# A change to a kernel

A Trainium2 kernel in raw Bass. Each change is traced through the code before it is run; then its result is given, and at the end why.

## The inputs

From the reference program:

~~~python
kernel_name = 'mk_adj_ffn_d1_adj_r2_4d13cf'
~~~

The reference program's inputs, by name, type and shape:

~~~text
x: float32 [16, 512, 128]
adj: float32 [512, 512]
L0_gnn_alpha_train: float32 [512]
L0_gnn_w: float32 [128, 128]
L0_gnn_d: float32 [128]
L0_gnn_fc_in_w: float32 [128, 128]
L0_gnn_fc_in_b: float32 [128]
L0_ffn_router_w: float32 [8, 128]
L0_ffn_w1: float32 [8, 341, 128]
L0_ffn_w2: float32 [8, 128, 341]
L0_ffn_w3: float32 [8, 341, 128]
~~~

## The kernel

This version passes the check below. Parts that the changes do not touch are left out, as marked.

~~~python
from contextlib import ExitStack
from math import comb
import numpy as np
import concourse.bass as bass
from concourse import mybir
F32 = mybir.dt.float32
F16 = mybir.dt.float16
U32 = mybir.dt.uint32
I32 = mybir.dt.int32
ALU = mybir.AluOpType
ACT = mybir.ActivationFunctionType
AX = mybir.AxisListType.X
P = 128
D = 128
N = 512
NC = N // P
NB = 16
TOKENS = NB * N
# ... lines 19 to 21 left out
GB = 4
NG = NB // GB
GT = GB * NC
E = 8
HID = 341
HC = 3
SLOT = 256
CAP = TOKENS + SLOT
DUMMY = E * CAP
ROWS = DUMMY + SLOT
NTILES = (2 * TOKENS + E * (SLOT - 1)) // SLOT
NTAB = 80
UNROLL = 8
NY = 4
FIRST = 16
ROW = D + 1 + E
MOVED = 16 * 2 * GB
assert MOVED == 16 * E
# ... lines 40 to 44 left out
def p2(n):
    return float(2.0 ** n)
C_ID, C_IOM, C_EB, C_TOK, C_SCAN, C_BIN, C_TILE, C_ONE, C_END = np.cumsum(
    [0, P, E, E, GT, P, 9, NTAB, E]).tolist()
def shape_constants():
# ... lines 50 to 53 left out
    tt = np.arange(GT)
    c[:, C_TOK:C_TOK + GT] = ((tt % GB) * NC + tt // GB)[None] * P + np.arange(P)[:, None]
    c[:, C_SCAN:C_SCAN + P] = (np.arange(P) % GT != 0)[None]
# ... lines 57 to 63 left out
    pad = np.zeros((SLOT, ROW), np.uint32)
    pad[:, D] = TOKENS + np.arange(SLOT)
    return c, h, pad
def wait_apart(eng, sem, value, tiny):
    eng.wait_ge(sem, value)
    tiny()
class Steps:
    def __init__(self, eng, sem, index, per):
        self.eng, self.sem, self.base, self.per, self.n = eng, sem, index * per, per, 0
    def done(self, ins):
        self.n += 1
        return ins.then_inc(self.sem, 1)
    def wait(self):
        self.eng.wait_ge(self.sem, self.base + self.n)
    def wait_apart(self, tiny):
        wait_apart(self.eng, self.sem, self.base + self.n, tiny)
    def end(self):
        assert self.n == self.per, (self.n, self.per)
def gnn_moe_kernel(nc, x, adj, adj_t, alpha, w_t, d, fc_w, fc_b, router_t, w1_t, w3_t, w2_t, c32, c16, pad, out):
    with ExitStack() as ctx:
        def sb(name, shape, dt):
            return ctx.enter_context(nc.sbuf_tensor(name, shape, dt))
        def sem(name):
            return ctx.enter_context(nc.semaphore(name))
        slots = nc.dram_tensor("slots", (ROWS, ROW), U32, kind="Internal").ap()
        k32 = sb("k32", [P, C_END], F32)
        k16 = sb("k16", [P, 3 * P], F16)
        ident16, tri16, ones16 = k16[:, 0:P], k16[:, P:2 * P], k16[:, 2 * P:3 * P]
        ident32 = k32[:, C_ID:C_ID + P]
        X = sb("X", [P, (NB + 2) * NC, D], F32)
# ... lines 94 to 96 left out
        B = sb("B", [P, 3, 2, NC, N], F16)
        sigc = sb("sigc", [P, NC], F32)
        alfc = sb("alfc", [P, NC], F32)
        G16 = sb("G16", [P, 2, 3, 3, D], F16)
        W1 = sb("W1", [P, 2, E, HC * P], F16)
        W3 = sb("W3", [P, 2, E, HC * P], F16)
        W2 = sb("W2", [P, 2, E, HC, D], F16)
        wr32 = sb("wr32", [P, E], F32)
        wr16 = sb("wr16", [P, 2, E], F16)
# ... lines 106 to 112 stand in the diff
        Uf = sb("Uf", [P, 2, GB * D], F32)
        U = sb("U", [P, 2, NC, GB * D], F16)
        stats = sb("stats", [P, 2, NC, 6], F32)
        mv = sb("mv", [P, 2, NC, 2], F32)
        var = sb("var", [P, 2, NC], F32)
# ... lines 118 to 122 left out
        stats2 = sb("stats2", [P, NC, NC, 6], F32)
        mv2 = sb("mv2", [P, NC, NC, 2], F32)
        var2 = sb("var2", [P, NC, NC], F32)
        rstd2 = sb("rstd2", [P, NC, NC], F32)
        xn2 = sb("xn2", [P, 2, NC, D], F32)
# ... lines 128 to 135 stand in the diff
        u16 = sb("u16", [P, 2, NC, 9], F16)
        bt = sb("bt", [P, 9], F32)
        btT = sb("btT", [9, D], F32)
        bcol = sb("bcol", [P, 1], F32)
        dcol = sb("dcol", [P, 2], F32)
        mx = sb("mx", [P, GT], F32)
        dl = sb("dl", [P, GT, E], F32)
        ex = sb("ex", [P, GT, E], F32)
        ssum = sb("ssum", [P, GT], F32)
        key = sb("key", [P, GT, E], F32)
        first = sb("first", [P, GT], F32)
        oh = sb("oh", [P, 2, GT, E], F32)
        rest = sb("rest", [P, GT, E], F32)
        m2 = sb("m2", [P, GT], F32)
        den = sb("den", [P, GT], F32)
        rden = sb("rden", [P, GT], F32)
        M16 = sb("M16", [P, E, GT], F16)
        incl = sb("incl", [P, E, GT], F32)
        pos = sb("pos", [P, E, GT], F32)
# ... lines 155 to 160 stand in the diff
        cnt = sb("cnt", [P, 4, E], F32)
        cnti = sb("cnti", [P, 2, E], I32)
        padrow = sb("padrow", [P, E], I32)
        z1w = Z1[:].rearrange("p k b d -> p (k b d)")
        uw = U[:].rearrange("p h k n -> p (h k n)").bitcast(F32)
        Gf = z1w[:, 0:9 * D].rearrange("p (r i d) -> p r i d", r=3, i=3)
        sig = z1w[:, 9 * D:9 * D + N]
# ... lines 168 to 170 left out
        ut = xn2[0:9].rearrange("p a k d -> p (a k d)")[:, 0:N]
        ind = stage[:, 0:3 * NTAB * E].rearrange("p (a t e) -> p a t e", a=3, t=NTAB)
        tabf = stage[:, 3 * NTAB * E:3 * NTAB * E + 6 * NTAB].rearrange("p (a t) -> p a t", a=6)
        tabi = stage[:, 3 * NTAB * E + 6 * NTAB:3 * NTAB * E + (10 + NY) * NTAB].bitcast(I32).rearrange("p (a t) -> p a t", a=4 + NY)
        Bw = B[:].rearrange("p a b k n -> p (a b k n)")
        at = [0]
        def carve(words16, dt, pattern, **k):
            a = Bw[:, at[0]:at[0] + words16]
            at[0] += words16
            if dt != F16:
                a = a.bitcast(dt)
            return a.rearrange(pattern, **k)
        XS = carve(UNROLL * 2 * 2 * ROW, U32, "p (r a w) -> p r a w", r=UNROLL, a=2)
        XSh, XSf = XS.bitcast(F16), XS.bitcast(F32)
        XTf = carve(2 * 2 * SLOT, F16, "p (r h s) -> p r h s", r=2, h=2)
        sil = carve(2 * 2 * HC * SLOT, F32, "p (r c s) -> p r c s", r=2, c=HC)
        hf = xn2[:].rearrange("p a k d -> p (a k d)")[:, 0:HC * SLOT].rearrange("p (c s) -> p c s", c=HC)
        Hh = carve(2 * 2 * HC * SLOT, F16, "p (r h c s) -> p r h c s", r=2, h=2, c=HC)
        Y = xn[:].rearrange("p q (r a) d -> p (q r) a d", a=2)
        assert at[0] <= 3 * 2 * NC * N
        ps = ctx.enter_context(nc.psum_tensor("ps", [P, 8, 512], F32))
        psT = ps[:, 0, :].bitcast(F16).rearrange("p (h n) -> p h n", h=2)
        psR = ps[:, 7, :]
        S = {}
        def s(name):
# ... lines 196 to 203 stand in the diff
            def step(t, u):
                if not isinstance(t, int) or t + 2 < NTILES:
                    early(t + 2, (u + 2) % UNROLL)
                if not isinstance(t, int) or t + 1 < NTILES:
                    front(t + 1, (u + 1) % UNROLL)
# ... lines 209 to 215 left out
            with eng.Fori(UNROLL, whole * UNROLL, UNROLL) as t0:
# ... lines 217 to 222 left out
        def _(sp):
            sp.dma_start(k32[:], c32).then_inc(s("in_w"), 16)
            sp.dma_start(wt, w_t).then_inc(s("in_w"), 16)
            sp.dma_start(dcol[:, 0:1], d).then_inc(s("in_w"), 16)
            sp.dma_start(fcw, fc_w).then_inc(s("in_w"), 16)
            sp.dma_start(bcol[:], fc_b).then_inc(s("in_w"), 16)
            sp.dma_start(alf, alpha.to_broadcast([P, N])).then_inc(s("in_a"), 16)
            sp.dma_start(adjT, adj_t.rearrange("(k p) n -> p k n", p=P)).then_inc(s("in_a"), 16)
            sp.dma_start(X[:, 0:GT, :], x_rows[:, 0:GT, :]).then_inc(s("in_x"), 16)
            sp.dma_start(adjN, adj.rearrange("(k p) n -> p k n", p=P)).then_inc(s("in_n"), 16)
            with nc.allow_non_contiguous_dma(reason="512 numbers"):
                sp.dma_start(alfc[:], alpha.rearrange("a (k p) -> p (a k)", p=P)).then_inc(s("in_n"), 16)
            sp.dma_start(k16[:], c16).then_inc(s("pad_st"), 16)
            sp.dma_start(wr32[:], router_t).then_inc(s("in_c"), 16)
            for g in range(1, NG):
                sp.wait_ge(s("in_x"), 16 * g)
                sp.dma_start(X[:, g * GT:(g + 1) * GT, :], x_rows[:, g * GT:(g + 1) * GT, :]).then_inc(s("in_x"), 16)
            sp.wait_ge(s("a_split"), 2)
            sp.dma_start(stage[:, 0:E * HID], w1_t).then_inc(s("in_f"), 16)
            sp.wait_ge(s("f_split"), 1)
            sp.dma_start(stage[:, 0:E * HID], w3_t).then_inc(s("in_f"), 16)
            sp.wait_ge(s("f_split"), 2)
            for c in range(HC):
                n = min(P, HID - c * P)
                sp.dma_start(stage[0:n, c * E * D:(c + 1) * E * D], w2_t[c * P:c * P + n, :]).then_inc(s("in_f"), 16)
            with sp.Fori(0, NG) as g:
# ... lines 249 to 266 stand in the diff
            with sp.Fori(1, NTILES // UNROLL) as i:
                for u in range(UNROLL):
                    load_tile(bass.ds(i * UNROLL + u, 1), u, FIRST + 32 * (UNROLL // NY * (i - 1) + u // NY + 1))
            for t in range(NTILES // UNROLL * UNROLL, NTILES):
                load_tile(slice(t, t + 1), t % UNROLL, FIRST + 32 * ((t - UNROLL) // NY + 1))
            for n in range(NY):
                sp.wait_ge(s(f"added{n}"), FIRST + 32 * ((NTILES + NY - 1 - n) // NY))
        @block.gpsimd
        def _(pool):
            tiny = lambda: nc.gpsimd.tensor_tensor(spare[:, 2:3], mhalf[:, 0:1], mhalf[:, 0:1], ALU.add).then_inc(s("tick"), 1)
            nc.gpsimd.memset(mhalf[:], -0.5).then_inc(s("mhalf"), 1)
            nc.gpsimd.memset(Uf[:, 0, :], 0.0).then_inc(s("zero_out"), 1)
            nc.gpsimd.memset(X[:, NB * NC:, :], 0.0).then_inc(s("zero_x"), 1)
            nc.gpsimd.memset(W1[:, :, :, HID:], 0.0)
            nc.gpsimd.memset(W3[:, :, :, HID:], 0.0)
            nc.gpsimd.memset(W2[:, :, :, HC - 1, :], 0.0).then_inc(s("zero_w"), 1)
            nc.gpsimd.memset(uall[:, :, 0:1], p2(SU)).then_inc(s("u0"), 1)
# ... lines 284 to 291 stand in the diff
                nc.gpsimd.tensor_tensor(rstd[:, q], var[:, q], mhalf[:], ALU.pow).then_inc(s("pow1"), 1)
                pool.wait_ge(s("pow1"), b + 1)
                nc.gpsimd.tensor_tensor(shift[:, q], negm[:, q], rstd[:, q], ALU.mult).then_inc(s("rstd"), 1)
            def ln1_lo(b, q):
                pool.wait_ge(s("xn_hi"), b + 1)
# ... lines 297 to 308 stand in the diff
                pool.wait_ge(s("pow2"), NC * g + q + 1)
                nc.gpsimd.tensor_tensor(shift2[:, q], negm2[:, q], rstd2[:, q], ALU.mult).then_inc(s("rstd2"), 1)
            def bias_add(b):
                pool.wait_ge(s("xn_ready"), b + 1)
                nc.gpsimd.tensor_tensor(X[:, bass.ds(b * NC, NC), :], X[:, bass.ds(b * NC, NC), :], biasf[:],
                                        ALU.add).then_inc(s("x_bias"), 1)
# ... lines 315 to 318 left out
            def body(g, tail, moves):
                if moves:
                    route(g - 2)
                for j in range(GB):
                    b = g * GB + j
# ... lines 324 to 360 stand in the diff
                before = [pool.value_load(tabi[0:1, 3 + n, col], min_val=FIRST, max_val=32 * NTAB) for n in range(NY)]
                for n in range(NY):
                    pool.wait_ge(s(f"added{n}"), before[n])
                pool.wait_ge(s("tick"), NG + t)
                wait_apart(pool, s("y_ready"), t + 1, tiny)
                for a in range(2):
                    nc.gpsimd.indirect_dma_start(
                        out=out, out_offset=bass.IndirectOffsetOnAxis(ap=XS[:, u, a, D:D + 1], axis=0),
                        in_=Y[:, u % NY, a, :], in_offset=None, compute_op=ALU.add).then_inc(s(f"added{u % NY}"), 16)
            with pool.Fori(0, NTILES // UNROLL) as i:
                for u in range(UNROLL):
                    add_tile(i * UNROLL + u, u, bass.ds(i * UNROLL + u, 1))
# ... lines 373 to 375 left out
        def _(act):
            copy = lambda o, i, sc=1.0: nc.scalar.activation(o, i, ACT.Copy, scale=sc)
# ... lines 378 to 381 left out
            def ln1_norm(b, q):
                act.wait_ge(s("rstd"), b + 1)
                for c in range(NC):
                    row = X[:, b * NC + c, :] if isinstance(b, int) else X[:, bass.ds(b * NC + c, 1), :].rearrange("p a d -> p (a d)")
                    ins = nc.scalar.activation(xn[:, q, c], row, ACT.Identity, scale=rstd[:, q, c:c + 1], bias=shift[:, q, c:c + 1])
                ins.then_inc(s("xn_ready"), 1)
            def ln1_hi(b, q):
                act.wait_ge(s("xn_ready"), b + 1)
                copy(Xh[:, q, 0], xn[:, q]).then_inc(s("xn_hi"), 1)
# ... lines 391 to 393 left out
            copy(B[:, 0, 0], adjT).then_inc(s("a_hi"), 1)
            act.wait_ge(s("a_full"), 2)
            copy(An[:, 0], adjN).then_inc(s("a_hi"), 1)
            for j in (1, 2):
                for i in range(NC):
                    act.wait_ge(s("pow_done"), (j - 1) * NC + i + 1)
                    copy(B[:, j, 0, i], ps[:, 4 + i, :], p2(SA[j + 1] - SA[1] - SA[j])).then_inc(s("pow_hi"), 1)
            def xt_evac(b, q):
                act.wait_ge(s("xt_done"), b + 1)
                copy(XT[:, q], psT).then_inc(s("xt_ready"), 1)
            def v_hi(b, q, r):
                act.wait_ge(s("v_done"), 2 * b + r + 1)
                copy(V[:, q, 0, r], ps[:, 1 + r, :], p2(SV[r + 1] - SA[r + 1])).then_inc(s("v_hi"), 1)
            def z_hi(b, j, cs):
                for c in cs:
                    act.wait_ge(s("z_done"), NC * b + c + 1)
                    z = ps[:, 3 + c % 2, 0:3 * D]
                    copy(Z2[:, 0, c, j, :], z[:, 0:D], p2(-SZ))
                    copy(Z1[:, c, j, :], z[:, D:2 * D], p2(-SZ)).then_inc(s("z_hi"), 1)
            def u_hi(g):
                for i in range(NC):
                    act.wait_ge(s("u_full"), NC * g + i + 1)
                    copy(U[:, 0, i], Uf[:, i % 2]).then_inc(s("u_hi"), 1)
            def ln2_norm(g, q):
                rows = X[:, bass.ds(g * GT, GT), :].rearrange("p (b k) d -> p b k d", k=NC)[:, :, q, :]
# ... lines 419 to 421 left out
                for c in range(GB):
                    ins = nc.scalar.activation(xn2[:, q % 2, c], rows[:, c, :], ACT.Identity, scale=rstd2[:, q, c:c + 1],
                                               bias=shift2[:, q, c:c + 1])
                ins.then_inc(s("xn2_ready"), 1)
            def ln2_hi(g, q, moved):
# ... lines 427 to 433 stand in the diff
            def expo(g):
                act.wait_ge(s("dl_ready"), g + 1)
                nc.scalar.activation(ex[:], dl[:], ACT.Exp, scale=p2(-SW)).then_inc(s("ex_ready"), 1)
            def weights(k):
                if k < 2:
                    act.wait_ge(s("in_f"), 16 * (k + 1))
                    src = stage[:, 0:E * HID].rearrange("p (e h) -> p e h", e=E)
                    copy((W1, W3)[k][:, 0, :, 0:HID], src, p2(SW)).then_inc(s("f_hi"), 1)
                else:
                    act.wait_ge(s("in_f"), 16 * (2 + HC))
                    act.wait_ge(s("zero_w"), 1)
                    for c in range(HC):
                        n = min(P, HID - c * P)
                        src = stage[0:n, c * E * D:(c + 1) * E * D].rearrange("p (e d) -> p e d", e=E)
                        ins = copy(W2[0:n, 0, :, c, :], src, p2(SW))
                    ins.then_inc(s("f_hi"), 1)
            def body(g, tail, moved):
                for j in range(GB):
                    b = g * GB + j
# ... lines 453 to 459 left out
                    if tail and j == 2:
                        ln2_hi(g - 1, 2, moved)
# ... lines 462 to 474 left out
                    if tail and j == 1:
                        ln2_norm(g - 1, 0)
                        ln2_hi(g - 1, 0, moved)
                        ln2_norm(g - 1, 1)
                        ln2_hi(g - 1, 1, moved)
                    if tail and j == 2:
                        rt_evac(g - 1, 0)
                        rt_evac(g - 1, 1)
                        ln2_hi(g - 1, 3, moved)
                    if not tail and j < 3:
                        weights(j)
                z_hi(g * GB + 3, 3, range(NC))
            body(0, False, False)
            body(1, True, False)
            with act.Fori(2, NG) as g:
                body(g, True, True)
# ... lines 491 to 497 stand in the diff
            def xt(t, u):
                q = u % 2
                act.reg_load(expert[u], tabi[0:1, 1, t:t + 1] if isinstance(t, int) else tabi[0:1, 1, bass.ds(t, 1)])
                act.wait_ge(s("fx_done"), t + 1)
                copy(XTf[:, q], ps[:, 6, 0:SLOT].bitcast(F16).rearrange("p (h s) -> p h s", h=2)).then_inc(s("fx_ready"), 1)
            def silu(t, q):
                for c in range(HC):
                    act.wait_ge(s(f"h_done{c}"), t + 1)
                    nc.scalar.activation(sil[:, q, c], ps[:, HC * q + c, 0:SLOT], ACT.Silu,
                                         scale=p2(-SW)).then_inc(s(f"sil{c}"), 1)
            expert = [act.alloc_register(f"act_expert{u}") for u in range(UNROLL)]
            def y_out(t, u):
                e = act.snap(expert[u], min_val=0, max_val=E - 1)
                act.wait_ge(s("y_done"), t + 1)
                if not (isinstance(t, int) and t < NY):
                    act.wait_ge(s(f"added{u % NY}"), y_free(t, u))
                for a in range(2):
# ... lines 515 to 525 stand in the diff
            v = nc.vector
            tiny = lambda: v.tensor_copy(spare[:, 0:1], spare[:, 1:2])
            v.memset(spare[:, 0:2], 0.0).then_inc(s("spare"), 1)
            dve.wait_ge(s("spare"), 1)
            def ln_stats(rows, q, name, index, st, m, ne, va, out_sem):
# ... lines 531 to 533 left out
                for c in range(NC):
                    ins = v.bn_stats(st_[:, c, :], rows(c))
# ... lines 536 to 541 left out
                v.tensor_scalar(ne[:, q], m_[:, :, 0], -1.0, None, ALU.mult)
                v.tensor_scalar(va_, m_[:, :, 1], EPS, None, ALU.add).then_inc(s(out_sem), 1)
                steps.end()
            def ln1_stats(b, q):
                ln_stats(lambda c: X[:, b * NC + c, :] if isinstance(b, int) else X[:, bass.ds(b * NC + c, 1), :].rearrange("p a d -> p (a d)"),
# ... lines 547 to 550 left out
            v.tensor_scalar(idt, ident32, 1.0 - DT, None, ALU.mult)
            w.done(v.tensor_copy(Wp[:, 0], ident32))
            w.wait()
            v.tensor_scalar(wd, wt, dcol[:, 1:2], None, ALU.mult).then_inc(s("wd"), 1)
            dve.wait_ge(s("wp_done"), 1)
            v.scalar_tensor_tensor(Wp[:, 1], ps[:, 7, 0:D], DT, idt, ALU.mult, ALU.add).then_inc(s("wp"), 1)
# ... lines 557 to 572 left out
            v.scalar_tensor_tensor(adjT, adjT, DT * 0.5 * p2(SA[1]), sig.unsqueeze(1).to_broadcast([P, NC, N]),
                                   ALU.mult, ALU.mult).then_inc(s("a_full"), 1)
# ... lines 575 to 580 left out
            for k in range(NC):
                ins = v.tensor_scalar(adjN[:, k, :], adjN[:, k, :], sigc[:, k:k + 1], DT * 0.5 * p2(SA[1]), ALU.mult, ALU.mult)
# ... lines 583 to 588 left out
            w.done(v.tensor_scalar(wr16[:, 0], wr32[:], p2(SW), None, ALU.mult))
            w.wait()
            v.scalar_tensor_tensor(wr16[:, 1], wr32[:], p2(SW), wr16[:, 0], ALU.mult, ALU.subtract).then_inc(s("router"), 1)
            dve.wait_ge(s("fw_done"), 3)
            for p in range(9):
                i, r = divmod(8 - p, 3)
                ins = v.tensor_scalar(Gf[:, r, 2 - i], ps[:, 1 + p // 3, (p % 3) * D:(p % 3 + 1) * D],
                                      comb(STEPS, p) * p2(SZ - SV[r]), None, ALU.mult)
            ins.then_inc(s("g_psum"), 1)
            dve.wait_ge(s("g_psum"), 1)
            for p in range(STEPS):
                for j in range(STEPS - p):
                    i, r = divmod(j, 3)
                    ins = v.scalar_tensor_tensor(Gf[:, r, 2 - i], Wp[:, p], DT * comb(p + j, j) * p2(SZ - SV[r]),
                                                 Gf[:, r, 2 - i], ALU.mult, ALU.add)
# ... lines 604 to 608 left out
            for j in (1, 2):
                for i in range(NC):
                    dve.wait_ge(s("pow_hi"), (j - 1) * NC + i + 1)
                    v.scalar_tensor_tensor(B[:, j, 1, i], ps[:, 4 + i, :], p2(SA[j + 1] - SA[1] - SA[j]), B[:, j, 0, i],
                                           ALU.mult, ALU.subtract).then_inc(s("pow_split"), 1)
# ... lines 614 to 619 left out
            for r in range(2):
                ins = v.tensor_scalar(uall[:, :, r + 1:r + 2], ps[:, 0, 0:8].rearrange("p (i r) -> p i r", r=2)[:, :, r:r + 1],
                                      p2(SU - SA[r + 1]), None, ALU.mult)
# ... lines 623 to 625 left out
            for n in (1, 2):
                dve.wait_ge(s("us_done"), 1 + n)
                w.done(v.tensor_scalar(uall[:, :, 3 * n:3 * n + 3], ps[:, 0, 12 * n:12 * n + 12].rearrange("p (i r) -> p i r", r=3),
                                       p2(-SA[3]), None, ALU.mult))
# ... lines 630 to 633 left out
            v.tensor_tensor(bt[:], ps[:, 0, 64:73], k32[:, C_BIN:C_BIN + 9], ALU.mult).then_inc(s("ub"), 1)
            dve.wait_ge(s("ut_done"), 1)
            w.done(v.tensor_copy(ut, ps[0:9, 4, :]))
            v.tensor_copy(btT[:], ps[0:9, 5, 0:D]).then_inc(s("ub"), 1)
            dve.wait_ge(s("bias_done"), 1)
            v.tensor_copy(biasf[:], ps[:, 6, :].rearrange("p (k d) -> p k d", k=NC)).then_inc(s("bias"), 1)
            v.tensor_copy(run[:], k32[:, C_EB:C_EB + E]).then_inc(s("route"), 1)
            w.done(v.tensor_copy(tok[:], k32[:, C_TOK:C_TOK + GT]))
# ... lines 642 to 649 stand in the diff
                                       ALU.mult, ALU.subtract).then_inc(s("v_split"), 1)
            def z_lo(b, j, cs):
                for c in cs:
                    if c == 0:
                        dve.wait_ge(s("x_bias"), b + 1)
                    dve.wait_ge(s("z_hi"), NC * b + c + 1)
                    z = ps[:, 3 + c % 2, 0:3 * D]
                    if isinstance(b, int):
                        row = X[:, b * NC + c, :]
                    else:
                        row = X[:, bass.ds(b * NC + c, 1), :].rearrange("p a d -> p (a d)")
                    v.scalar_tensor_tensor(row, z[:, 2 * D:3 * D], p2(-SZ), row, ALU.mult, ALU.add)
                    v.scalar_tensor_tensor(Z2[:, 1, c, j, :], z[:, 0:D], p2(-SZ), Z2[:, 0, c, j, :],
                                           ALU.mult, ALU.subtract).then_inc(s("z_split"), 1)
            def u_all(g):
# ... lines 665 to 667 left out
                for i in range(NC):
# ... lines 669 to 671 left out
                    v.scalar_tensor_tensor(Uf[:, i % 2], ps[:, 5 + i % 2, :], p2(-SA[3]), Z1[:, i].rearrange("p b d -> p (b d)"),
                                           ALU.mult, ALU.add).then_inc(s("u_full"), 1)
# ... lines 674 to 676 left out
            def x2_chunk(g, q):
                st = Steps(dve, s("x2_steps"), g * NC + q, 1)
                dve.wait_ge(s("s2_done"), 2 * NC * g + NC + q + 1)
                rows = X[:, bass.ds(g * GT, GT), :].rearrange("p (b k) d -> p b k d", k=NC)[:, :, q, :]
                st.done(v.scalar_tensor_tensor(rows, ps[:, 5 + q % 2, :].rearrange("p (b d) -> p b d", b=GB), p2(-SA[3]), rows,
                                               ALU.mult, ALU.add))
                st.wait()
                row = lambda c: rows[:, c, :]
# ... lines 685 to 691 stand in the diff
            wide = lambda a: a.unsqueeze(2).to_broadcast([P, GT, E])
            def first_choice(g):
                st = Steps(dve, s("first"), g, 4)
                dve.wait_ge(s("logits"), g + 1)
                st.done(v.tensor_reduce(mx[:], lg, AX, ALU.max))
                st.wait()
                v.tensor_tensor(dl[:], lg, wide(mx[:]), ALU.subtract).then_inc(s("dl_ready"), 1)
                dve.wait_ge(s("dl_ready"), g + 1)
                st.done(v.scalar_tensor_tensor(key[:], dl[:], 0.0, iom, ALU.is_equal, ALU.mult))
# ... lines 701 to 703 left out
                st.done(v.tensor_tensor(oh[:, 0], key[:], wide(first[:]), ALU.is_equal))
                st.end()
            def second_choice(g):
# ... lines 707 to 709 left out
                st.done(v.scalar_tensor_tensor(rest[:], oh[:, 0], -2.0, ex[:], ALU.mult, ALU.add))
                st.wait()
                st.done(v.tensor_reduce(m2[:], rest[:], AX, ALU.max))
                v.tensor_reduce(ssum[:], ex[:], AX, ALU.add)
                st.wait()
                st.done(v.tensor_tensor(key[:], rest[:], wide(m2[:]), ALU.is_equal))
                st.wait()
                st.done(v.tensor_tensor(key[:], key[:], iom, ALU.mult))
# ... lines 718 to 720 left out
                st.done(v.tensor_tensor(oh[:, 1], key[:], wide(first[:]), ALU.is_equal))
                st.wait()
                v.tensor_tensor(M16[:].rearrange("p e t -> p t e"), oh[:, 0], oh[:, 1], ALU.add).then_inc(s("mask"), 1)
                st.end()
            def gates(g):
                st = Steps(dve, s("gates"), g, 5)
                dve.wait_ge(s("mask"), g + 1)
                st.done(v.scalar_tensor_tensor(den[:], ssum[:], 1e-9, m2[:], ALU.mult, ALU.add))
# ... lines 729 to 740 stand in the diff
                dve.wait_ge(s("prefix"), g + 1)
                total = psR[:, 2 * P:3 * P]
                before = psR[:, P:2 * P].rearrange("p (e t) -> p e t", e=E)
                st.done(v.tensor_tensor_scan(incl[:].rearrange("p e t -> p (e t)"), k32[:, C_SCAN:C_SCAN + P], total, 0.0,
                                             ALU.mult, ALU.add))
# ... lines 746 to 748 left out
                st.done(v.tensor_tensor(pos[:], pos[:], before, ALU.add))
                st.wait()
                st.done(v.tensor_tensor(pos[:], pos[:], run[:].unsqueeze(2).to_broadcast([P, E, GT]), ALU.add))
                st.wait()
                v.tensor_tensor(run[:], run[:], incl[:, :, GT - 1], ALU.add)
                for k in range(2):
                    ins = v.tensor_tensor(prod[:, k], oh[:, k], pos[:].rearrange("p e t -> p t e"), ALU.mult)
                st.done(ins)
                st.wait()
                st.done(v.tensor_reduce(slotf[:].rearrange("p k t -> p (k t)"), prod[:].rearrange("p k t e -> p (k t) e"),
# ... lines 759 to 765 stand in the diff
                if k < 2:
                    src = stage[:, 0:E * HID].rearrange("p (e h) -> p e h", e=E)
                    t = (W1, W3)[k]
                    ins = v.scalar_tensor_tensor(t[:, 1, :, 0:HID], src, p2(SW), t[:, 0, :, 0:HID], ALU.mult, ALU.subtract)
                else:
                    dve.wait_ge(s("zero_w"), 1)
                    for c in range(HC):
                        n = min(P, HID - c * P)
                        src = stage[0:n, c * E * D:(c + 1) * E * D].rearrange("p (e d) -> p e d", e=E)
                        ins = v.scalar_tensor_tensor(W2[0:n, 1, :, c, :], src, p2(SW), W2[0:n, 0, :, c, :],
                                                     ALU.mult, ALU.subtract)
                ins.then_inc(s("f_split"), 1)
            def body(g, tail):
                for j in range(GB):
                    b = g * GB + j
# ... lines 781 to 784 left out
                    if j == 2:
                        dve.wait_ge(s("in_x"), 16 * (min(g + 2, NG) if isinstance(g, int) else NG))
# ... lines 787 to 809 left out
                z_lo(g * GB + 3, 3, (0,))
                if tail:
                    gates(g - 1)
                z_lo(g * GB + 3, 3, (1, 2, 3))
# ... lines 814 to 828 left out
            st.done(v.tensor_copy(run3[:], run[:]))
            st.wait()
            first_choice(NG - 1)
            second_choice(NG - 1)
            gates(NG - 1)
            place(NG - 1)
            st = Steps(dve, s("tab_steps"), 0, 19)
# ... lines 836 to 842 stand in the diff
            st.done(v.tensor_scalar(cnti[:, 1], cnti[:, 0], SLOT.bit_length() - 1, None, ALU.logical_shift_right))
            st.wait()
            st.done(v.tensor_copy(cnt[:, 1], cnti[:, 1]))
            st.wait()
            st.done(v.tensor_tensor_scan(cnt[:, 2], k32[:, C_ONE:C_ONE + E], cnt[:, 1], 0.0, ALU.mult, ALU.add))
            st.done(v.tensor_scalar(cnt[:, 3], cnt[:, 1], -float(SLOT), float(CAP), ALU.mult, ALU.add))
# ... lines 849 to 853 left out
            v.tensor_tensor(ind[:, 1], ind[:, 0], over(cnt[:, 3]), ALU.mult)
            st.done(v.tensor_tensor(ind[:, 2], ind[:, 0], over(cnt[:, 1]), ALU.mult))
            st.wait()
            st.done(v.tensor_reduce(tabf[:, 0:3].rearrange("p a t -> p (a t)"), ind[:].rearrange("p a t e -> p (a t) e"),
                                    AX, ALU.add))
            st.wait()
            v.tensor_scalar(tabf[:, 5], tile_no, cnt[:, 2, E - 1:E], 0.0, ALU.subtract, ALU.max).then_inc(s("unneeded"), 1)
            dve.wait_ge(s("unneeded"), 1)
            st.done(v.tensor_tensor(tabf[:, 2], tabf[:, 2], tabf[:, 5], ALU.add))
            st.wait()
            st.done(v.scalar_tensor_tensor(tabf[:, 3], tile_no, float(SLOT), tabf[:, 1], ALU.mult, ALU.add))
            st.wait()
            v.tensor_scalar(tabi[:, 1], tabf[:, 0], float(E - 1), None, ALU.min)
            v.tensor_scalar(tabi[:, 0], tabf[:, 3], float(DUMMY), None, ALU.min)
            for n in range(NY):
                ins = v.tensor_scalar(tabi[:, 3 + n], tabf[:, 2], float(NY - 1 - n), None, ALU.add)
            st.done(ins)
            st.wait()
            waits = tabi[:, 3:3 + NY]
            st.done(v.tensor_scalar(waits, waits, NY.bit_length() - 1, 5, ALU.logical_shift_right, ALU.logical_shift_left))
            st.done(v.tensor_scalar(tabf[:, 3], tabf[:, 3], float(SLOT), None, ALU.add))
            st.wait()
            st.done(v.tensor_scalar(waits, waits, FIRST, None, ALU.add))
            st.done(v.tensor_tensor(ind[:, 0], tabf[:, 3].unsqueeze(2).to_broadcast([P, NTAB, E]), over(run3[:]), ALU.is_le))
            st.wait()
            st.done(v.tensor_reduce(tabf[:, 5], ind[:, 0], AX, ALU.add))
            st.wait()
            st.done(v.tensor_tensor(tabf[:, 5], tabf[:, 5], tabf[:, 0], ALU.add))
# ... lines 882 to 888 stand in the diff
                def whole(c):
                    dve.wait_ge(s(f"sil{c}"), t + 1)
                    v.scalar_tensor_tensor(hf[:, c], ps[:, HC * q + c, SLOT:2 * SLOT], p2(-SW), sil[:, q, c],
                                           ALU.mult, ALU.mult).then_inc(s(f"h_whole{c}"), 1)
# ... lines 893 to 909 left out
        def _(pe):
            mm = nc.tensor.matmul
            def passes(out_ap, lhs, rhs, first, last):
                mm(out_ap, lhs(0), rhs(0), start=first, stop=False)
                mm(out_ap, lhs(0), rhs(1), start=False, stop=False)
                return mm(out_ap, lhs(1), rhs(0), start=False, stop=last)
# ... lines 916 to 940 left out
            pe.wait_ge(s("pad_st"), 16)
# ... lines 942 to 966 left out
            def xt(b, q):
                pe.wait_ge(s("xn_split"), b + 1)
                if not (isinstance(b, int) and b < 1):
                    pe.wait_ge(s("xt_ready"), b)
                for h in range(2):
                    for c in range(NC):
                        ins = nc.tensor.transpose(psT[:, h, c * P:(c + 1) * P], Xh[:, q, h, c, :], ident16)
                ins.then_inc(s("xt_done"), 1)
            def vv(b, q):
                if not (isinstance(b, int) and b < 1):
# ... lines 977 to 981 left out
            def zz(b, q, cs=range(NC)):
                pe.wait_ge(s("xt_ready"), b + 1)
                pe.wait_ge(s("v_split"), 2 * b + 2)
                for c in cs:
                    if not (isinstance(b, int) and b < 1 and c < 2):
                        pe.wait_ge(s("z_split"), NC * b + c - 1)
                    n = slice(c * P, (c + 1) * P)
                    for r in range(3):
                        ins = passes(ps[:, 3 + c % 2, 0:3 * D], lambda h: XT[:, q, h, n] if r == 0 else V[:, q, h, r - 1, n],
                                     lambda h: G16[:, h, r].rearrange("p i d -> p (i d)"), r == 0, r == 2)
                    ins.then_inc(s("z_done"), 1)
            def s2(g, second):
# ... lines 994 to 996 left out
                else:
                    src = lambda h, k: Z2[:, h, k].rearrange("p b d -> p (b d)")
                    pe.wait_ge(s("z_split"), NC * GB * (g + 1))
# ... lines 1000 to 1011 left out
            def rt(g, q):
                pe.wait_ge(s("xn2_lo"), NC * g + q + 1)
                if q < 2:
                    pe.wait_ge(s("x2_steps"), NC * g + q + 3)
                else:
                    pe.wait_ge(s("rt_ready"), NC * g + q - 1)
                bank = ps[:, 5 + q % 2, :].bitcast(F16)
# ... lines 1019 to 1025 stand in the diff
                if q == 0:
                    pe.wait_ge(s("route"), g + 1)
                for t in range(GB):
                    tt = q * GB + t
                    ins = passes(psR[:, tt * E:(tt + 1) * E], lambda h: XR[:, q % 2, h, t], lambda h: wr16[:, h], True, True)
# ... lines 1031 to 1037 left out
            def body(g, tail):
                for j in range(GB):
                    b = g * GB + j
# ... lines 1041 to 1059 left out
                zz(g * GB + 3, 1, (0, 1, 2))
                if tail:
                    prefix(g - 1)
                zz(g * GB + 3, 1, (3,))
# ... lines 1064 to 1078 left out
            def early(t, u):
                q = u % 2
                if isinstance(t, int):
                    pe.reg_load(expert[u], tabi[0:1, 1, t:t + 1])
                    pe.wait_ge(s(f"xs{u}"), 16 * (t // UNROLL + 1))
                else:
                    pe.reg_load(expert[u], tabi[0:1, 1, bass.ds(t, 1)])
                    pe.wait_ge(s(f"xs{u}"), 16 // UNROLL * (t - u) + 16)
                if not (isinstance(t, int) and t < 1):
                    pe.wait_ge(s("fx_ready"), t)
                bank = ps[:, 6, 0:SLOT].bitcast(F16)
                for h in range(2):
                    for a in range(2):
                        n = (h * 2 + a) * P
                        ins = nc.tensor.transpose(bank[:, n:n + P], XSh[:, u, a, h * D:(h + 1) * D], ident16)
                ins.then_inc(s("fx_done"), 1)
            def front(t, u):
                q = u % 2
                e = pe.snap(expert[u], min_val=0, max_val=E - 1)
                pe.wait_ge(s("fx_ready"), t + 1)
                for c in range(HC):
                    if not (isinstance(t, int) and t < 2):
                        pe.wait_ge(s(f"h_whole{c}"), t - 1)
                    for n, W in enumerate((W1, W3)):
                        wp = lambda h: W[:, h, bass.ds(e, 1), c * P:(c + 1) * P].rearrange("p a h -> p (a h)")
                        o = ps[:, HC * q + c, n * SLOT:(n + 1) * SLOT]
# ... lines 1105 to 1109 left out
            def back(t, u):
                q = u % 2
                e = pe.snap(expert[u], min_val=0, max_val=E - 1)
                pe.wait_ge(s("h_parts"), t + 1)
                if not (isinstance(t, int) and t < 1):
                    pe.wait_ge(s("y_ready"), t)
                for a in range(2):
                    o = ps[:, 7, a * D:(a + 1) * D]
                    for c in range(HC):
                        wp = lambda h: W2[:, h, bass.ds(e, 1), c, :].rearrange("p a d -> p (a d)")
# ... lines 1120 to 1122 left out
def kernel(x, adj, L0_gnn_alpha_train, L0_gnn_w, L0_gnn_d, L0_gnn_fc_in_w, L0_gnn_fc_in_b, L0_ffn_router_w,
# ... lines 1124 to 1127 left out
    c32, c16, pad = shape_constants()
    w1, w2, w3 = np.asarray(L0_ffn_w1), np.asarray(L0_ffn_w2), np.asarray(L0_ffn_w3)
    arrays = {
# ... lines 1131 to 1133 left out
        "in_alpha": f(np.asarray(L0_gnn_alpha_train).reshape(1, N)),
# ... lines 1135 to 1144 left out
        "in_pad": pad,
# ... lines 1146 to 1148 left out
    out = nc.dram_tensor("out_rows", (TOKENS + SLOT, D), F32, kind="ExternalOutput").ap()
    gnn_moe_kernel(nc, *args, out)
    r = _run(nc, [arrays], core_ids=[0])
    return np.asarray(r.results[0]["out_rows"])[0:TOKENS].reshape(NB, N, D)
~~~

## The check

Each version is built for the chip and then run in the instruction-level simulator with its race detector on. The run must end, and the outputs must be finite and agree with the reference within bounds. A version can fail by a data race, a semaphore race, a deadlock, NaN or inf, wrong values, a read of memory that it has not written, or a refusal by the build. The simulator fills memory that was never written with NaN and refuses most reads of bytes that still belong to an earlier tile.

## Change 1, to the kernel above

~~~diff
--- before.py
+++ after.py
@@ -106,7 +106,8 @@
         xn = sb("xn", [P, 2, NC, D], F32)
         Xh = sb("Xh", [P, 2, 2, NC, D], F16)
         XT = sb("XT", [P, 2, 2, N], F16)
-        V = sb("V", [P, 2, 2, 2, N], F16)
+        Vw = sb("Vw", [P, GT * ROW], F32)
+        V = Vw[:, 0:4 * N].bitcast(F16).rearrange("p (q h r n) -> p q h r n", q=2, h=2, r=2)
         Z2 = sb("Z2", [P, 2, NC, GB, D], F16)
         An = Z2[:].rearrange("p a k b d -> p a k (b d)")
         Z1 = sb("Z1", [P, NC, GB, D], F32)
@@ -128,8 +129,7 @@
         spare = sb("spare", [P, 3], F32)
         mhalf = sb("mhalf", [P, NC], F32)
         pay = sb("pay", [P, GT, ROW], U32)
-        payh = pay[:].bitcast(F16)
-        payf = pay[:].bitcast(F32)
+        pay_last = Vw[:].bitcast(U32).rearrange("p (t w) -> p t w", t=GT)
         XR = sb("XR", [P, 2, 2, NC, P], F16)
         biasf = sb("biasf", [P, NC, D], F32)
         uall = sb("uall", [P, NC, 9], F32)
@@ -155,6 +155,7 @@
         prod = sb("prod", [P, 2, GT, E], F32)
         slotf = sb("slotf", [P, 2, GT], F32)
         idx = sb("idx", [P, 2, GT], U32)
+        idx_last = sb("idx_last", [P, 2, GT], U32)
         run = sb("run", [P, E], F32)
         run3 = sb("run3", [P, E], F32)
         tok = sb("tok", [P, GT], F32)
@@ -196,8 +197,17 @@
             if name not in S:
                 S[name] = sem(name)
             return S[name]
+        def payload(g):
+            last = isinstance(g, int) and g == NG - 1
+            return (pay_last, idx_last[:]) if last else (pay[:], idx[:])
         x_rows = x.rearrange("b (k p) d -> p (b k) d", p=P)
         out_rows = out[0:TOKENS, :].rearrange("(t p) d -> p t d", p=P)
+        def pad_stores(eng, experts):
+            eng.wait_ge(s("pad_st"), 16)
+            eng.wait_ge(s("regions"), 1)
+            for e in experts:
+                row = eng.value_load(padrow[0:1, e:e + 1], min_val=0, max_val=DUMMY - SLOT)
+                eng.dma_start(slots[bass.ds(row, SLOT), :], pad).then_inc(s("pad_st"), 16)
         def y_free(t, u):
             return FIRST + (32 * (t // NY) if isinstance(t, int) else 32 // NY * (t - u % NY))
         def tiles_loop(eng, early, front, back):
@@ -249,18 +259,20 @@
                 sp.wait_ge(s("x2_steps"), NC * (g + 1))
                 sp.dma_start(out_rows[:, bass.ds(g * GT, GT), :], X[:, bass.ds(g * GT, GT), :]).then_inc(s("out_st"), 16)
             sp.wait_ge(s("out_st"), 16 * NG)
-            for n in (2, 3):
-                sp.wait_ge(s(f"added{n}"), FIRST)
+            for name in ("added2", "added3", "moved_last"):
+                sp.wait_ge(s(name), FIRST)
+            for q in range(NC):
+                sp.wait_ge(s(f"moved{q}"), MOVED * (NG - 1))
+            pad_stores(sp, range(0, E // 2))
             sp.wait_ge(s("table"), 1)
             def load_tile(col, u, u_free=None):
                 r = sp.value_load(tabi[0:1, 0, col], min_val=0, max_val=DUMMY)
-                moved = sp.value_load(tabi[0:1, 3 + NY, col], min_val=(NG - 1) * MOVED, max_val=NG * MOVED)
+                moved = sp.value_load(tabi[0:1, 3 + NY, col], min_val=FIRST, max_val=FIRST + NC * MOVED)
                 padded = sp.value_load(tabi[0:1, 2, col], min_val=16, max_val=16 + MOVED)
                 if u_free is not None:
                     sp.wait_ge(s(f"added{u % NY}"), u_free)
                 sp.wait_ge(s("pad_st"), padded)
-                for q in range(NC):
-                    sp.wait_ge(s(f"moved{q}"), moved)
+                sp.wait_ge(s("moved_last"), moved)
                 sp.dma_start(XS[:, u], slots[bass.ds(r, SLOT), :].rearrange("(p a) w -> p a w", a=2)).then_inc(s(f"xs{u}"), 16)
             for t in range(UNROLL):
                 load_tile(slice(t, t + 1), t)
@@ -284,8 +296,8 @@
             pool.wait_ge(s("zero_out"), 1)
             for a in range(2):
                 nc.gpsimd.dma_start(out[TOKENS + a * P:TOKENS + (a + 1) * P, :], Uf[:, 0, 0:D]).then_inc(s(f"added{a}"), 16)
-                nc.gpsimd.dma_start(slots[DUMMY + a * P:DUMMY + (a + 1) * P, :], pad[a * P:(a + 1) * P, :]).then_inc(
-                    s(f"added{2 + a}"), 16)
+            for r0, r1, name in ((0, P, "added2"), (P, P + P // 2, "added3"), (P + P // 2, SLOT, "moved_last")):
+                nc.gpsimd.dma_start(slots[DUMMY + r0:DUMMY + r1, :], pad[r0:r1, :]).then_inc(s(name), 16)
             pool.wait_ge(s("mhalf"), 1)
             def ln1_rstd(b, q):
                 pool.wait_ge(s("var"), b + 1)
@@ -297,12 +309,14 @@
                 nc.gpsimd.tensor_tensor(Xh[:, q, 1], xn[:, q], Xh[:, q, 0], ALU.subtract).then_inc(s("xn_split"), 1)
             def route(g):
                 wait_apart(pool, s("route"), g + 2, tiny)
-            def scatters(tiles):
+            def scatters(g, tiles):
+                rows, places = payload(g)
+                last = isinstance(g, int) and g == NG - 1
                 for tt in tiles:
                     for k in range(2):
                         nc.gpsimd.indirect_dma_start(
-                            out=slots, out_offset=bass.IndirectOffsetOnAxis(ap=idx[:, k, tt:tt + 1], axis=0),
-                            in_=pay[:, tt, :], in_offset=None).then_inc(s(f"moved{tt // GB}"), 16)
+                            out=slots, out_offset=bass.IndirectOffsetOnAxis(ap=places[:, k, tt:tt + 1], axis=0),
+                            in_=rows[:, tt, :], in_offset=None).then_inc(s("moved_last" if last else f"moved{tt // GB}"), 16)
             def ln2_rstd(g, q):
                 pool.wait_ge(s("var2"), NC * g + q + 1)
                 nc.gpsimd.tensor_tensor(rstd2[:, q], var2[:, q], mhalf[:], ALU.pow).then_inc(s("pow2"), 1)
@@ -324,37 +338,32 @@
                     ln1_lo(b + 1, (j + 1) % 2)
                     ln1_rstd(b + 2, j % 2)
                     if moves and j == 0:
-                        scatters(range(0, 3))
+                        scatters(g - 2, range(0, 3))
                     if moves and j == 1:
-                        scatters(range(6, 8))
+                        scatters(g - 2, range(6, 8))
                     bias_add(b)
                     if moves and j == 0:
-                        scatters(range(3, 6))
+                        scatters(g - 2, range(3, 6))
                     if moves and j == 1:
-                        scatters(range(8, 10))
+                        scatters(g - 2, range(8, 10))
                     if tail and j == 1:
                         ln2_rstds(g - 1, moves)
             def ln2_rstds(g, moves):
                 for q in range(NC):
                     ln2_rstd(g, q)
                     if moves:
-                        scatters(((10,), (11,), (12, 13), (14, 15))[q])
+                        scatters(g - 1, ((10,), (11,), (12, 13), (14, 15))[q])
             body(0, False, False)
             body(1, True, False)
             with pool.Fori(2, NG) as g:
                 body(g, True, True)
             route(NG - 2)
-            scatters(range(0, 7))
-            ln2_rstd(NG - 1, 0)
-            scatters((7,))
-            ln2_rstd(NG - 1, 1)
-            scatters((8, 9))
-            ln2_rstd(NG - 1, 2)
-            scatters((10, 11))
-            ln2_rstd(NG - 1, 3)
-            scatters(range(12, GT))
+            scatters(NG - 2, range(0, 7))
+            for q in range(NC):
+                ln2_rstd(NG - 1, q)
+                scatters(NG - 2, (7 + q,) if q < 3 else range(10, GT))
             route(NG - 1)
-            scatters(range(GT))
+            scatters(NG - 1, range(GT))
             pool.wait_ge(s("table"), 1)
             pool.wait_ge(s("out_st"), 16 * NG)
             def add_tile(t, u, col):
@@ -427,7 +436,7 @@
                 act.wait_ge(s("xn2_ready"), NC * g + q + 1)
                 if moved:
                     act.wait_ge(s(f"moved{q}"), MOVED * g)
-                copy(payh[:, q * GB:(q + 1) * GB, 0:D], xn2[:, q % 2]).then_inc(s("xn2_hi"), 1)
+                copy(payload(g)[0].bitcast(F16)[:, q * GB:(q + 1) * GB, 0:D], xn2[:, q % 2]).then_inc(s("xn2_hi"), 1)
             def rt_evac(g, q):
                 act.wait_ge(s("rt_done"), NC * g + q + 1)
                 copy(XR[:, q % 2].rearrange("p h t n -> p (h t n)"), ps[:, 5 + q % 2, :].bitcast(F16)).then_inc(s("rt_ready"), 1)
@@ -491,7 +500,7 @@
             u_hi(NG - 1)
             for q in range(NC):
                 ln2_norm(NG - 1, q)
-                ln2_hi(NG - 1, q, True)
+                ln2_hi(NG - 1, q, False)
             for q in range(NC):
                 rt_evac(NG - 1, q)
             expo(NG - 1)
@@ -515,11 +524,8 @@
                     ins = nc.scalar.activation(Y[:, u % NY, a], ps[:, 7, a * D:(a + 1) * D], ACT.Identity,
                                                scale=XSf[:, u, a, bass.ds(e + (D + 1), 1)])
                 ins.then_inc(s("y_ready"), 1)
-            act.wait_ge(s("pad_st"), 16)
+            pad_stores(act, range(E // 2, E))
             act.wait_ge(s("table"), 1)
-            for e in range(E):
-                row = act.value_load(padrow[0:1, e:e + 1], min_val=0, max_val=DUMMY - SLOT)
-                act.dma_start(slots[bass.ds(row, SLOT), :], pad).then_inc(s("pad_st"), 16)
             tiles_loop(act, xt, lambda t, u: silu(t, u % 2), y_out)
         @block.vector
         def _(dve):
@@ -642,8 +648,8 @@
             w.wait()
             dve.wait_ge(s("zero_x"), 1)
             dve.wait_ge(s("zero_out"), 1)
-            for a in range(2):
-                dve.wait_ge(s(f"added{a}"), FIRST)
+            for name in ("added0", "added1", "moved_last"):
+                dve.wait_ge(s(name), FIRST)
             def v_lo(b, q, r):
                 dve.wait_ge(s("v_hi"), 2 * b + r + 1)
                 v.scalar_tensor_tensor(V[:, q, 1, r], ps[:, 1 + r, :], p2(SV[r + 1] - SA[r + 1]), V[:, q, 0, r],
@@ -685,7 +691,8 @@
                 ln_stats(row, q, "ln2_st", g * NC + q, stats2, mv2, negm2, var2, "var2")
             def ln2_lo(g, q):
                 dve.wait_ge(s("xn2_hi"), NC * g + q + 1)
-                v.tensor_tensor(payh[:, q * GB:(q + 1) * GB, D:2 * D], xn2[:, q % 2], payh[:, q * GB:(q + 1) * GB, 0:D],
+                rows = payload(g)[0].bitcast(F16)[:, q * GB:(q + 1) * GB, :]
+                v.tensor_tensor(rows[:, :, D:2 * D], xn2[:, q % 2], rows[:, :, 0:D],
                                 ALU.subtract).then_inc(s("xn2_lo"), 1)
             lg = psR[:, 0:P].rearrange("p (t e) -> p t e", e=E)
             iom = k32[:, C_IOM:C_IOM + E].unsqueeze(1).to_broadcast([P, GT, E])
@@ -729,12 +736,12 @@
                 v.tensor_tensor(rest[:], M16[:].rearrange("p e t -> p t e"), ex[:], ALU.mult)
                 st.wait()
                 st.done(v.tensor_scalar(den[:], den[:], 1.0, p2(SW), ALU.add, ALU.mult))
-                v.tensor_copy(pay[:, :, D], tok[:])
+                v.tensor_copy(payload(g)[0][:, :, D], tok[:])
                 st.wait()
                 st.done(v.reciprocal(rden[:], den[:]))
                 st.done(v.tensor_scalar(tok[:], tok[:], float(GT * P), None, ALU.add))
                 st.wait()
-                st.done(v.tensor_tensor(payf[:, :, D + 1:], rest[:], wide(rden[:]), ALU.mult))
+                st.done(v.tensor_tensor(payload(g)[0].bitcast(F32)[:, :, D + 1:], rest[:], wide(rden[:]), ALU.mult))
                 st.end()
             def place(g):
                 st = Steps(dve, s("place"), g, 6)
@@ -759,7 +766,7 @@
                                         AX, ALU.add))
                 st.wait()
                 dve.wait_ge(s("gates"), 5 * (g + 1))
-                v.tensor_copy(idx[:], slotf[:]).then_inc(s("route"), 1)
+                v.tensor_copy(payload(g)[1], slotf[:]).then_inc(s("route"), 1)
                 st.end()
             def weights(k):
                 dve.wait_ge(s("f_hi"), k + 1)
@@ -836,7 +843,7 @@
             first_row = k32[:, C_EB:C_EB + E]
             dve.wait_ge(s("route"), NG + 1)
             st.done(v.tensor_tensor(cnt[:, 0], run[:], first_row, ALU.subtract))
-            v.tensor_copy(padrow[:], run[:])
+            v.tensor_copy(padrow[:], run[:]).then_inc(s("regions"), 1)
             st.wait()
             st.done(v.tensor_scalar(cnti[:, 0], cnt[:, 0], float(SLOT - 1), None, ALU.add))
             st.wait()
@@ -882,7 +889,7 @@
             st.wait()
             st.done(v.tensor_scalar(tabf[:, 5], tabf[:, 5], float(E - 1), 0.0, ALU.subtract, ALU.max))
             st.wait()
-            v.tensor_scalar(tabi[:, 3 + NY], tabf[:, 5], -float(MOVED), float(NG * MOVED), ALU.mult, ALU.add)
+            v.tensor_scalar(tabi[:, 3 + NY], tabf[:, 5], -float(NC * MOVED), float(FIRST + NC * MOVED), ALU.mult, ALU.add)
             v.tensor_scalar(tabi[:, 2], tabf[:, 5], -float(MOVED), float(MOVED + 16), ALU.mult, ALU.add).then_inc(s("table"), 1)
             st.end()
             def hidden(t, q):
@@ -1019,7 +1026,7 @@
                 for h in range(2):
                     for t in range(GB):
                         ins = nc.tensor.transpose(bank[:, (h * GB + t) * P:(h * GB + t + 1) * P],
-                                                  payh[:, q * GB + t, h * D:(h + 1) * D], ident16)
+                                                  payload(g)[0].bitcast(F16)[:, q * GB + t, h * D:(h + 1) * D], ident16)
                 ins.then_inc(s("rt_done"), 1)
             def logits(g, q):
                 pe.wait_ge(s("rt_ready"), NC * g + q + 1)
~~~

### Trace

**Step 1. The diff, hunk by hunk.**
- `V` becomes a view of `Vw` [P, GT*ROW] F32.
- `payh` and `payf` go; `pay_last` is a U32 view of `Vw`.
- `idx_last` is added.
- `payload(g)` picks buffers. `pad_stores` waits `pad_st` 16 and `regions` 1, loads `padrow`, stores pads.
- SP waits `added2`, `added3`, `moved_last`, `moved0..3`, issues experts 0 to 3, and `load_tile` waits `moved_last`.
- Pool splits the dummy store into three. Scatters take `g`; the last group increments `moved_last`. The tail order changes.
- ACT: `ln2_hi` writes through `payload`, its last call passes `moved=False`, and pads 4 to 7 go before the `table` wait.
- DVE: a start wait on `moved_last`; `ln2_lo`, `gates`, `place` use `payload`; `regions` is incremented; the table's moved column gets new constants.
- PE transposes read `payload(g)`.

**Step 2. Shapes of the overlay.** ROW = 128+1+8 = 137, so `Vw` holds 16*137 = 2192 words (8768 B). `V` needs 2*2*2*512 = 4096 fp16 = 2048 words = 4N, which matches `Vw[:, 0:4 * N]`. `pay_last` [P,16,137] uses all 2192 words. Bitcast to F16, a row has 274 elements: 0:128 hi, 128:256 lo, then words 128 (token) and 129 to 136 (gates). Growth is 576 + 128 = 704 B per partition. The total cannot be formed, since allocations are left out.

**Step 3. Which calls get the last buffers?** NG = 4. Loop bodies use Fori values up to 3 and pass `g - 1` or `g - 2`, at most group 2, and not Python ints, so they get `pay`/`idx`. The printed calls `ln2_hi(NG - 1, ...)`, `gates(NG - 1)`, `place(NG - 1)`, `scatters(NG - 1, ...)` pass int 3. The tail calls of `ln2_lo` and `rt` are left out. `ln2_rstds(g - 1, moves)` scatters its own `g - 1`, group g-2 of the body, consistent with the tiles 0 to 9 there.

**Step 4. Can `pay_last` be written while `V` is live?** The first writer is `ln2_hi(3, 0)` on ACT. It waits `xn2_ready`, whose norm needs `rstd2`, from `var2`, from `x2_chunk(3, 0)`, which waits `s2_done`. PE's `s2` first half waits `z_split` >= NC*GB*(g+1) = 64, ahead of the second half. Every `z_split` follows a `z_done`, so PE's `zz` reads of `V` for block 15 are complete. X has NB+2 blocks, so a prefetch may also produce `V` for block 16. `v_hi` would then be in ACT's loop and `v_lo` in DVE's, both earlier in each strict FIFO queue than the tail; DVE's later steps with semaphore waits precede `var2`. No printed `zz` reads that block. The chain orders the overlay.

**Step 5. Is each word of `pay_last` written before scatter?** hi comes from ACT (`xn2_hi`), lo from DVE (`xn2_lo`), word D from `tensor_copy`, D+1 onward from the `rden` multiply. `place(3)` waits `gates` >= 20 before writing `idx_last` and raising `route` to 5. Pool's `route(3)` waits `route` >= 5. The token copy has no increment of its own, but later `gates` steps on the same queue are waited. PE reads after `xn2_lo`. All 137 words are filled, and rows stay U32 into U32 `slots`, so no DMA cast arises.

**Step 6. What did the removed ACT wait protect?** `ln2_hi(3, q, True)` waited `moved{q}` >= 384 so that group 2's scatters were done with `pay`; also, by transitivity, with `idx` before `place(3)`. Both now have separate storage. For `idx` at group 2: `ln2_hi(2, q)` in the g=3 trip still waits 256, so group 1's reads are over before `place(2)`. `gates(3)` no longer touches `pay`. Nothing printed besides these two buffers is read by the scatters.

**Step 7. Pool's tail tiles.** 0 to 6, then (7), (8), (9), then 10 to 15: each once. Per q there are 4 tiles*2*16 = 128 increments, three groups give 384 = MOVED*(NG-1), exactly SP's wait. None of Pool's `ln2_rstd` calls waits on something behind these scatters.

**Step 8. `moved_last` arithmetic.** The dummy part gives 16; group 3 gives 32*16 = 512; total 528. The flag in `tabf[:, 5]`: experts above e count E-1-e, plus e, plus 1 if row+256 <= `run3[e]`, minus 7: 0 or 1. The table gives 528 - 512*flag: 528 or 16, the stated bounds. A flag-1 tile needs groups 0 to 2, covered by SP's earlier 384 waits. Unneeded tiles: `tabf[:, 0]` = 8, flag 1, row DUMMY; SP has waited all three dummy parts (128+64+64 = 256 rows).

**Step 9. Can a scatter meet the wait for 16 in place of the dummy store?** DVE waits `moved_last` >= FIRST before its main work, so `route` 5 follows the dummy completion, and group 3's increments follow that. The wait for 528 needs every increment. The Trainium skill's DMA page warns that two DMAs in flight on one semaphore can fill each other's count; here only the full total is awaited, or a value complete before others start.

**Step 10. `pad_st` from two queues.** k16 gives 16, eight pads give 128, total 144 = MOVED+16. Waits are 16 or 144. SP and ACT each wait 16 before adding, and PE consumed k16 long before `regions`. So ACT seeing 32 is harmless: 16 was reached only by k16. Flag-0 tiles wait for 144, both queues.

**Step 11. Is `padrow` ready, and are the pad rows free?** `padrow` copy increments `regions` itself; both engines wait it before `value_load`. `run` was final after `place(3)`, with `route` >= NG+1 waited. Pads cover run[e] to run[e]+255, below (e+1)*CAP since at most 8192 tokens land per expert. Scatters write below run[e], so ACT's pads need no order against groups 2 or 3. The dummy rows start at DUMMY, disjoint as well.

**Step 12. Cycles?** SP blocks on `out_st`, group 2 scatters and `regions`; none depends on SP's later work. ACT blocks on `regions` after `expo(3)`, its last contribution to DVE's routing. DVE does not wait on pads. Pool waits `table` after its scatters. No cycle.

**Step 13. Weighing.** No fault was found. The riskiest new access is ACT's first write of `pay_last` over `V`, closed by `pe.wait_ge(s("z_split"), NC * GB * (g + 1))` and the `s2_done` to `rstd2` chain. Residual risk lies in the left-out tail calls and SBUF allocations. The forecast is a pass.

Verdict before the run: it passes the check (chance of passing: 85 in 100).

### Result

The version passed the check.

## Why change 1 passed

A near version failed with a semaphore race:

~~~text
SemaphoreRace: SP (I-195) waits for semaphore $115 moved0 >= 384, which can be met by Pool (I-1525) (incremented it to 272), Pool (I-1528) (incremented it to 288), Pool (I-1531) (incremented it to 304), Pool (I-1534) (incremented it to 320), Pool (I-1537) (incremented it to 336), Pool (I-1540) (incremented it to 352), Pool (I-1543) (incremented it to 368), Pool (I-1546) (incremented it to 384) and also by Pool (I-1639) (incremented it to 400), Pool (I-1642) (incremented it to 416), Pool (I-1645) (incremented it to 432), Pool (I-1648) (incremented it to 448), Pool (I-1651) (incremented it to 464), Pool (I-1654) (incremented it to 480), Pool (I-1657) (incremented it to 496), Pool (I-1660) (inc [cut]
~~~

From that version to this one:

~~~diff
--- before.py
+++ after.py
@@ -260,17 +260,18 @@
                 sp.dma_start(out_rows[:, bass.ds(g * GT, GT), :], X[:, bass.ds(g * GT, GT), :]).then_inc(s("out_st"), 16)
             sp.wait_ge(s("out_st"), 16 * NG)
-            for n in (2, 3):
-                sp.wait_ge(s(f"added{n}"), FIRST)
+            for name in ("added2", "added3", "moved_last"):
+                sp.wait_ge(s(name), FIRST)
+            for q in range(NC):
+                sp.wait_ge(s(f"moved{q}"), MOVED * (NG - 1))
             pad_stores(sp, range(0, E // 2))
             sp.wait_ge(s("table"), 1)
             def load_tile(col, u, u_free=None):
                 r = sp.value_load(tabi[0:1, 0, col], min_val=0, max_val=DUMMY)
-                moved = sp.value_load(tabi[0:1, 3 + NY, col], min_val=(NG - 1) * MOVED, max_val=NG * MOVED)
+                moved = sp.value_load(tabi[0:1, 3 + NY, col], min_val=FIRST, max_val=FIRST + NC * MOVED)
                 padded = sp.value_load(tabi[0:1, 2, col], min_val=16, max_val=16 + MOVED)
                 if u_free is not None:
                     sp.wait_ge(s(f"added{u % NY}"), u_free)
                 sp.wait_ge(s("pad_st"), padded)
-                for q in range(NC):
-                    sp.wait_ge(s(f"moved{q}"), moved)
+                sp.wait_ge(s("moved_last"), moved)
                 sp.dma_start(XS[:, u], slots[bass.ds(r, SLOT), :].rearrange("(p a) w -> p a w", a=2)).then_inc(s(f"xs{u}"), 16)
             for t in range(UNROLL):
@@ -296,6 +297,6 @@
             for a in range(2):
                 nc.gpsimd.dma_start(out[TOKENS + a * P:TOKENS + (a + 1) * P, :], Uf[:, 0, 0:D]).then_inc(s(f"added{a}"), 16)
-                nc.gpsimd.dma_start(slots[DUMMY + a * P:DUMMY + (a + 1) * P, :], pad[a * P:(a + 1) * P, :]).then_inc(
-                    s(f"added{2 + a}"), 16)
+            for r0, r1, name in ((0, P, "added2"), (P, P + P // 2, "added3"), (P + P // 2, SLOT, "moved_last")):
+                nc.gpsimd.dma_start(slots[DUMMY + r0:DUMMY + r1, :], pad[r0:r1, :]).then_inc(s(name), 16)
             pool.wait_ge(s("mhalf"), 1)
             def ln1_rstd(b, q):
@@ -311,9 +312,10 @@
             def scatters(g, tiles):
                 rows, places = payload(g)
+                last = isinstance(g, int) and g == NG - 1
                 for tt in tiles:
                     for k in range(2):
                         nc.gpsimd.indirect_dma_start(
                             out=slots, out_offset=bass.IndirectOffsetOnAxis(ap=places[:, k, tt:tt + 1], axis=0),
-                            in_=rows[:, tt, :], in_offset=None).then_inc(s(f"moved{tt // GB}"), 16)
+                            in_=rows[:, tt, :], in_offset=None).then_inc(s("moved_last" if last else f"moved{tt // GB}"), 16)
             def ln2_rstd(g, q):
                 pool.wait_ge(s("var2"), NC * g + q + 1)
@@ -647,6 +649,6 @@
             dve.wait_ge(s("zero_x"), 1)
             dve.wait_ge(s("zero_out"), 1)
-            for a in range(2):
-                dve.wait_ge(s(f"added{a}"), FIRST)
+            for name in ("added0", "added1", "moved_last"):
+                dve.wait_ge(s(name), FIRST)
             def v_lo(b, q, r):
                 dve.wait_ge(s("v_hi"), 2 * b + r + 1)
@@ -888,5 +890,5 @@
             st.done(v.tensor_scalar(tabf[:, 5], tabf[:, 5], float(E - 1), 0.0, ALU.subtract, ALU.max))
             st.wait()
-            v.tensor_scalar(tabi[:, 3 + NY], tabf[:, 5], -float(MOVED), float(NG * MOVED), ALU.mult, ALU.add)
+            v.tensor_scalar(tabi[:, 3 + NY], tabf[:, 5], -float(NC * MOVED), float(FIRST + NC * MOVED), ALU.mult, ALU.add)
             v.tensor_scalar(tabi[:, 2], tabf[:, 5], -float(MOVED), float(MOVED + 16), ALU.mult, ALU.add).then_inc(s("table"), 1)
             st.end()
~~~

The place most easily broken is the count on `moved0` to `moved3`. The new buffers let the last `ln2_hi` run with `moved=False`. The old `act.wait_ge(s(f"moved{q}"), MOVED * g)`, 384 for group 3, had also kept group 3's increments behind group 2's last one.

In the near version group 3 still incremented `moved{tt // GB}`. The message shows SP's wait `moved0 >= 384` met by group 2's eight increments, 272 to 384, and also by later ones from 400 up. The waiting line is likely the one in `load_tile`.

The message points to the rule: for a `>=` wait, an increment that could stand in for one of those meant for it must be ordered after the wait or after the increments meant for it. The Trainium skill's DMA page gives the chip's reason: two DMAs in flight on one semaphore can fill each other's count.

Here `then_inc(s("moved_last" if last else f"moved{tt // GB}"), 16)` stops `moved0` to `moved3` at 128 * 3 = 384, exactly SP's wait. `moved_last` reaches 16 by the dummy store alone. DVE's wait for it precedes `route` 5, so all group 3 increments come later. The table then asks only 16 or the full 16 + 32 * 16 = 528. The pass itself says nothing about a chip; this version was not run there.

The trace in hindsight. The forecast was right. Steps 7, 8 and 9 decided it: three groups give 128 * 3 = 384 as the whole total of each `moved{q}`, `moved_last` totals 528, and the dummy store's 16 is complete before group 3 starts. Step 6 names only the buffers behind the removed wait; its second job, holding group 3's increments behind those that the wait for 384 counts, is absent, though step 7's total closes that risk. Step 4's chain through `s2` and the block 16 prefetch rests partly on left-out lines, as do the tail calls of `ln2_lo` and `rt`. The pass settles the residual doubts about those calls and the SBUF space.

To carry over. When double storage lets a buffer-reuse wait be dropped, check whether that wait also kept later DMA increments apart from an intermediate count on the same semaphore; if so, the later transfers need their own semaphore or another ordering.
